# Transformer decoder block: self-attention, cross-attention, feed-forward and a second attention

A Trainium2 kernel in raw Bass, and a series of changes to it. Each change is traced through the code, then its result is given.

The 4096 tokens are cut into 16 chunks of 256, and each engine runs its own program over trips `n`, in which the later stages lag `pre` by `MAX_LAG` to `LAST_LAG` trips. In each trip `walk` divides the work into 32 slots and advances generators for the `pre`, `mid`, `cross` and `last` chains, beside the row maxima and scores of self-attention. `sp` moves data between DRAM and SBUF, the PE multiplies into PSUM, the scalar engine does exponentials and copies, the DVE does maxima, residuals and normalisation, and `pool` does bias additions and splits into bf16 parts. Only semaphores order the engines; each loop semaphore starts at `ON = 1` and counts upwards by chunk or by group of heads.

## The inputs

The reference program's inputs, by name, type and shape:

~~~text
x: float32 [4, 1024, 256]
ctx_1024: float32 [4, 154, 256]
L0_xattn_Wq1: float32 [256, 256]
L0_xattn_Wkv1: float32 [256, 512]
L0_xattn_Wo1: float32 [256, 256]
L0_xattn_bo1: float32 [256]
L0_xattn_Wq2: float32 [256, 256]
L0_xattn_Wkv2: float32 [256, 512]
L0_xattn_Wo2: float32 [256, 256]
L0_xattn_bo2: float32 [256]
L0_xattn_Wff1: float32 [256, 2048]
L0_xattn_bff1: float32 [2048]
L0_xattn_Wff2: float32 [1024, 256]
L0_xattn_bff2: float32 [256]
L0_xattn_ln1_s: float32 [256]
L0_xattn_ln1_b: float32 [256]
L0_xattn_ln2_s: float32 [256]
L0_xattn_ln2_b: float32 [256]
L0_xattn_ln3_s: float32 [256]
L0_xattn_ln3_b: float32 [256]
L1_xattn_Wq: float32 [256, 256]
L1_xattn_bq: float32 [256]
L1_xattn_Wk: float32 [256, 256]
L1_xattn_bk: float32 [256]
L1_xattn_Wv: float32 [256, 256]
L1_xattn_bv: float32 [256]
~~~

## The kernel

This version passes the check below. Parts that the changes do not touch are left out, as marked.

~~~python
from contextlib import ExitStack
import concourse.bass as bass
from concourse import mybir
F32 = mybir.dt.float32
BF16 = mybir.dt.bfloat16
ALU = mybir.AluOpType
ACT = mybir.ActivationFunctionType
AX_X = mybir.AxisListType.X
P = 128
B, S, D = 4, 1024, 256
H, DH = 16, 16
KD = D // P
CTX = 154
CT = CTX // 2
NCT = B * 2
CH = 256
TT = CH // P
NCH = B * S // CH
G = 4
W = P // G
NG = B * H // G
QH, QW = 2, 512
KT = S // P
STEPS = QH * KT
SLOTS = 2 * STEPS
NQ = S // P
PAIRS = G * NQ
FF = 4 * D
FM = FF // P
EPS = 1e-5
SCALE = 64 ** -0.5
GELU_A = 1.702
PART_AT = ((0, 1, 2), (2, 1, 0))
STACK = ((0, 1, 0), (1, 2, 2))
ROWS = 6 * DH
SHIFT = 2
MAX_LAG, ATT_LAG, MID_LAG, CROSS_LAG, LAST_LAG = 4, 5, 9, 10, 11
PRE_STEPS, MID_STEPS, CROSS_STEPS, LAST_STEPS = 8, 9, 36, 27
PRE_AT, CROSS_AT, LAST_AT = (1, 3, 24), (0, 0, 24), (1, 1, 32)
CROSS_LOAD, DEN_LOAD, DEN_INV, LAST_LOAD = 26, 25, 27, 29
SUB = 3
MAX_FROM, MAX_OVER, MAX_TURN = 4, 25, 29
def stages(n):
    return (n < NCH,) + tuple(0 <= n - lag < NCH for lag in (MAX_LAG, ATT_LAG, MID_LAG, CROSS_LAG, LAST_LAG))
ON = 1
SEGMENTS = [(0, 4), (4, 6), (6, 8), (8, 10), (10, 12), (12, 16), (16, 20), (20, 22), (22, 24), (24, 26), (26, 27)]
def share(total, slot, at):
    if slot < at[0] or total == 0:
        return 0
    return 1 + min(total - 1, max(0, -(-(total - 1) * (slot + 1 - at[1]) // (at[2] - at[1]))))
def max_tiles(at):
    return min(2 * PAIRS, max(0, -(-2 * PAIRS * (at + 1 - SUB * MAX_FROM) // (SUB * MAX_OVER))))
def xattn_kernel(nc, t, out):
    ctx = ExitStack()
    with ctx:
        def sb(name, shape, dt=F32):
            return ctx.enter_context(nc.sbuf_tensor(name, shape, dt))
        def ps(name, shape):
            return ctx.enter_context(nc.psum_tensor(name, shape, F32))
        def sem(name):
            return ctx.enter_context(nc.semaphore(name))
        parts_s = nc.dram_tensor("parts_s", (2, B * P * 3, KD, S), BF16).ap()
        v_s = nc.dram_tensor("v_s", (B * S, H * W), F32).ap()
        o1_s = nc.dram_tensor("o1_s", (B * H * W, S), F32).ap()
        q2_s = nc.dram_tensor("q2_s", (NCH * P * 3, KD, CH), BF16).ap()
        o2_s = nc.dram_tensor("o2_s", (NCH * H * W, CH), F32).ap()
        k2_s = nc.dram_tensor("k2_s", (P * 3, B, KD * CTX), BF16).ap()
        v2_s = nc.dram_tensor("v2_s", (B * CTX, H * W), F32).ap()
        kp_s = nc.dram_tensor("kp_s", (D, B * CTX), F32).ap()
        vp_s = nc.dram_tensor("vp_s", (B * CTX, D), F32).ap()
# ... lines 71 to 195 left out
        def loop_sem(name):
            loop_sems.append(sem(name))
            return loop_sems[-1]
# ... lines 199 to 214 left out
        a_qkst = loop_sem("pre_parts_stored")
        a_vst = loop_sem("pre_v_stored")
        g_stack = loop_sem("att_stacks_loaded")
        g_mt = loop_sem("att_max_tile")
        g_mx = loop_sem("att_max")
        g_mp = loop_sem("att_max_of_pairs")
        g_mT = loop_sem("att_max_turned")
        g_shi = loop_sem("att_shift_hi")
        g_slo = loop_sem("att_shift_lo")
        g_shl = loop_sem("att_shift_loaded")
        g_s = loop_sem("att_scores")
        g_e = loop_sem("att_exp")
        g_av = loop_sem("att_pv")
        g_o = loop_sem("att_o_copied")
        g_ost = [loop_sem(f"att_o_stored{i}") for i in range(QH)]
        c_x0 = loop_sem("mid_x_loaded")
        c_in = loop_sem("mid_in_loaded")
        c_kv = loop_sem("cross_ctx_loaded")
        c_xb = [loop_sem(f"post_x_bias{i}") for i in range(3)]
        c_den = [loop_sem(f"post_den_loaded{i}") for i in range(2)]
        c_rd = [loop_sem(f"post_inv_den{i}") for i in range(2)]
        c_inv = [loop_sem(f"post_inv_stored{i}") for i in range(2)]
        c_on = [loop_sem(f"post_o_normed{i}") for i in range(2)]
        c_wo = [loop_sem(f"post_wo{i}") for i in range(2)]
        c_x = [loop_sem(f"post_x{i + 1}") for i in range(3)]
        c_st = [loop_sem(f"post_stats{i}") for i in range(2)]
        c_mv = [loop_sem(f"post_mean_var{i}") for i in range(2)]
        c_ve = [loop_sem(f"post_var_eps{i}") for i in range(2)]
        c_rs = [loop_sem(f"post_rstd{i}") for i in range(2)]
        c_xn = [loop_sem(f"post_normalised{i}") for i in range(2)]
        c_T = [loop_sem(f"post_turned{i}") for i in range(3)]
# ... lines 246 to 285 left out
        def q2_heads(f):
            h0 = 3 * (f % Q2F)
            return f // Q2F, h0, min(3, H - h0)
        def within(v, hi):
            return v if isinstance(v, int) else nc.s_assert_within(
                v, 0, hi, skip_runtime_bounds_check_because="the loops' bounds are fixed by the shapes")
        def run(eng, body, segments):
            for n0, n1 in segments:
                if n1 - n0 <= 2:
                    for n in range(n0, n1):
                        body(n, n % 2, stages(n), stages(n - 1)[2], stages(n + 1))
                    continue
                with eng.Fori(n0 // 2, n1 // 2) as pair:
                    for u in range(2):
                        body(pair * 2 + u, u, stages(n0 + u), stages(n0 + u - 1)[2], stages(n0 + u + 1))
        def walk(n, flags, pre, mid, cross, last, att_work, max_work, tail, loads=lambda slot: None):
            has_pre, has_max, has_att, has_mid, has_cross, has_last = flags
            def pre_mid():
                work = mid(n - MID_LAG, has_pre) if has_mid else iter(())
                for _ in range(2 * has_mid):
                    next(work)
                    yield
                if has_pre:
                    yield from pre(n)
                yield from work
            chains = [
                (last(n - LAST_LAG) if has_last else iter(()), LAST_STEPS * has_last, LAST_AT),
                (cross(n - CROSS_LAG) if has_cross else iter(()), CROSS_STEPS * has_cross, CROSS_AT),
                (pre_mid(), PRE_STEPS * has_pre + MID_STEPS * has_mid, PRE_AT),
            ]
            def advance(i, slot):
                work, total, at = chains[i]
                for _ in range(share(total, slot - 1, at), share(total, slot, at)):
                    next(work)
            for slot in range(SLOTS):
                if has_max:
                    max_work(SUB * slot)
                if has_att:
                    att_work(slot)
                if has_max:
                    max_work(SUB * slot + 1)
                advance(0, slot)
                if has_max:
                    max_work(SUB * slot + 2)
                advance(1, slot)
                advance(2, slot)
                loads(slot)
            tail()
            assert all(next(work, None) is None for work, _, _ in chains)
        block = ctx.enter_context(nc.Block())
        @block.sync
        def _(sp):
            def wt(w):
                return w.rearrange("(k p) n -> p k n", p=P)
            def row(v):
                return v.partition_broadcast(P)
            def load_x(p):
                sp.dma_start(pre_x[:, :, :], t["x"].rearrange("b s d -> (b s) d").rearrange(
                    "(c i p) d -> c p i d", i=TT, p=P)[p]).then_inc(a_x, 16)
            for sem_ in loop_sems:
                sp.sem_inc(sem_, ON)
            load_x(0)
            at = 0
            for name in VECTORS:
                rows = t[name].shape[0] // P
                sp.dma_start(cols_n[at:at + rows, :], t[name].rearrange("(k p) -> k p", p=P)).then_inc(s_load, 16)
                at += rows
            for dst, name in ((wq1, "Wq1"), (wkv1, "Wkv1")):
# ... lines 354 to 368 left out
            def context():
                sp.wait_ge(s_k2hi, 4)
                sp.wait_ge(s_k2mid, 4)
                sp.wait_ge(s_k2lo, 4)
                for i in range(3):
                    sp.dma_start(k2_s.rearrange("(p t) b n -> t p (b n)", t=3)[PART_AT[1][i]],
                                 k2_part[i].rearrange("p b k n -> p (b k n)")).then_inc(s_store, 16)
                sp.wait_ge(s_kpb, 4)
                sp.dma_start(kp_s.rearrange("(k p) n -> p k n", p=P), kp_all[:, :, :]).then_inc(s_store, 16)
                sp.wait_ge(s_v2c, NCT)
                sp.dma_start(v2_s.rearrange("(c p) n -> p c n", p=CT), v2_all).then_inc(s_store, 16)
                sp.wait_ge(s_vpb, NCT)
                sp.dma_start(vp_s.rearrange("(c p) n -> p c n", p=CT), vp_all).then_inc(s_store, 16)
                sp.wait_ge(s_store, 6 * 16)
            def wait(of, count):
                sp.wait_ge(of, count)
                sp.sem_inc(p_sp, 1)
            def pre(p):
                for _ in range(4):
                    yield
# ... lines 389 to 426 left out
                dram, tile = packed(which, rows)
                sp.dma_start(dram, tile).then_inc(c_inv[which], 16)
            def load_sums(dst, rows, done):
                for k in range(KD):
                    sp.dma_start(dst[:, k, :], rows.rearrange("(k h w) s -> k h w s", k=KD, w=W)[k, :, 0:DH, :]
                                 ).then_inc(done, 16)
            def load_inv(dst, rows, done):
                for k in range(KD):
                    sp.dma_start(dst[:, k, :], rows.rearrange("(k h w) s -> k h w s", k=KD, w=W)[
                        k, :, DH:DH + 1, :].to_broadcast([P // DH, DH, CH])).then_inc(done, 16)
            def mid(o, has_pre):
                b, c = within(o // (S // CH), B - 1), o % (S // CH)
                wait(c_q2, ON + o)
                wait(c_x[0], ON + o)
                sp.dma_start(x0[:, :, :], t["x"].rearrange("b s d -> (b s) d").rearrange(
                    "(c i p) d -> c p i d", i=TT, p=P)[o]).then_inc(c_x0, 16)
                for i in range(QH):
                    wait(g_ost[i], ON + (o // (S // CH) + 1) * (H // G) * 16)
                rows = o1_s.rearrange("(b r) (c s) -> b c r s", b=B, s=CH)[b, c]
                load_den(0, rows)
                load_sums(oT, rows, c_in)
                yield
                wait(c_rd[0], ON + o + 1)
                store_inv(0, rows)
                yield
                wait(c_inv[0], ON + (o + 1) * 16)
                load_inv(den, rows, c_in)
                for _ in range(MID_STEPS - 3):
                    yield
                wait(c_q2lo, ON + o + 1)
                sp.dma_start(q2_s.rearrange("(o p t) k s -> o p (t k s)", p=P, t=3)[o],
                             q2_parts[:, :, :].rearrange("p t n -> p (t n)")).then_inc(c_q2st, 16)
                yield
            def load_cross(o):
# ... lines 461 to 476 left out
                sp.dma_start(v2[:, :, :], v2_s.rearrange("(b a p) n -> b p a n", b=B, p=CT)[b]).then_inc(c_kv, 16)
            def cross(o):
                for _ in range(14):
                    yield
                wait(c_slo, ON + o + 1)
                for row_, part in ((ROWS, sh2_hi), (ROWS + 1, sh2_lo)):
                    sp.dma_start(q2st[row_:row_ + 1, :, :].rearrange("a h (i p) -> a (h i) p", i=TT),
                                 part[:, :]).then_inc(c_shl, 16)
                for _ in range(11):
                    yield
                store_o2(o, 0)
                for _ in range(10):
                    yield
                store_o2(o, 1)
                yield
# ... lines 492 to 495 left out
            def o2_rows(o):
                return o2_s.rearrange("(o r) s -> o r s", o=NCH)[o]
# ... lines 498 to 515 left out
            def last(o):
                for _ in range(LAST_STEPS - 1):
                    yield
                wait(c_out, ON + (o + 1) * 2)
                sp.dma_start(out.rearrange("b s d -> (b s) d").rearrange(
                    "(c i p) d -> c p i d", i=TT, p=P)[o], xb[:, :, :]).then_inc(c_outst, 16)
                yield
            def body(n, u, flags, att_before, after):
                has_max, has_att = flags[1:3]
                grp, m = n - ATT_LAG, n - MAX_LAG
                def store_o(group, qh):
                    wait(g_o, ON + group * QH + qh + 1)
                    sp.dma_start(o1_s.rearrange("(m p) (q s) -> m q p s", p=P, q=QH)[group, qh],
                                 o_sb[:, qh, :]).then_inc(g_ost[qh], 16)
                if has_max:
                    load_stacks(m, u)
                if att_before:
                    store_o(grp - 1, 1)
                def max_work(at):
                    if at == SUB * MAX_TURN:
                        wait(g_slo, ON + m + 1)
                        for row_, part in ((ROWS, sh_hi), (ROWS + 1, sh_lo)):
                            sp.dma_start(qst[u][row_:row_ + 1, :, :].rearrange("a j (q p) -> a (j q) p", p=P),
                                         part[:, :]).then_inc(g_shl, 16)
                def att_work(slot):
                    if slot == SLOTS // 2 + 2:
                        store_o(grp, 0)
                def loads(slot):
                    if after[4] and slot == CROSS_LOAD:
                        load_cross(n + 1 - CROSS_LAG)
                    if after[5]:
                        for at, step in ((DEN_LOAD, load_last_den), (DEN_INV, store_last_inv),
                                         (LAST_LOAD, load_last), (SLOTS - 1, load_last_inv)):
                            if slot == at:
                                step(n + 1 - LAST_LAG)
                walk(n, flags, pre, mid, cross, last, att_work, max_work, lambda: None, loads)
# ... lines 552 to 556 left out
        def _(pool):
            nc.gpsimd.memset(ident[:, :], 0.0).then_inc(s_const, 1)
            pool.wait_ge(s_const, 1)
            nc.gpsimd.affine_select(out=ident[:, :], in_=ident[:, :], compare_op=ALU.not_equal, fill=1.0, base=0,
                                    pattern=[[-1, P]], channel_multiplier=1).then_inc(s_const, 1)
            nc.gpsimd.memset(neghalf[:, :], -0.5).then_inc(s_const, 1)
            v = v_sb[:, :, :, :]
            nc.gpsimd.memset(v, 0.0).then_inc(s_const, 1)
            pool.wait_ge(s_const, 4)
            nc.gpsimd.memset(v[:, :, :, DH:DH + 1], 1.0).then_inc(s_const, 1)
            def context():
                nc.gpsimd.memset(v2_all, 0.0).then_inc(s_zero, 1)
                pool.wait_ge(s_zero, 1)
                nc.gpsimd.memset(v2_all.rearrange("p c (h w) -> p (c h) w", w=W)[:, :, DH:DH + 1], 1.0).then_inc(s_zero, 1)
                pool.wait_ge(s_cols, 1)
                nc.gpsimd.tensor_scalar(b_tanh[:, :], bff1[:, FM:2 * FM], GELU_A / 2, 0.0, ALU.mult, ALU.add).then_inc(s_bias, 1)
                nc.gpsimd.tensor_scalar(b_half[:, :], bff1[:, FM:2 * FM], 0.5, 0.0, ALU.mult, ALU.add).then_inc(s_bias, 1)
                for f in range(4):
                    k, bs = f // 2, slice((f % 2) * B // 2, (f % 2 + 1) * B // 2)
                    pool.wait_ge(s_k2rest, f + 1)
                    nc.gpsimd.tensor_copy(k2_part[1][:, bs, k, :], k2_rest[:, f % 2, :, :]).then_inc(s_k2mid, 1)
                    pool.wait_ge(s_k2mid, f + 1)
                    nc.gpsimd.tensor_tensor(k2_part[2][:, bs, k, :], k2_rest[:, f % 2, :, :],
                                            k2_part[1][:, bs, k, :], ALU.subtract).then_inc(s_k2lo, 1)
            def rstd(mean_var, var_eps, rstd_, ready, eps_done, done, count):
                pool.wait_ge(ready, ON + count * 2)
                pool.sem_inc(p_pool, 1)
                nc.gpsimd.tensor_scalar(var_eps[:, :], mean_var[:, :, 1], EPS, 0.0, ALU.add, ALU.add).then_inc(eps_done, 1)
                pool.wait_ge(eps_done, ON + count)
                nc.gpsimd.tensor_tensor(rstd_[:, :], var_eps[:, :], neghalf[:, :], ALU.pow).then_inc(done, 1)
            def parts(x, part, at, copied, hi_ready, rest_ready, mid_ready, lo_ready, count):
                hi, mid, lo = [part[:, i, :] for i in at]
                pool.wait_ge(hi_ready, ON + count)
                pool.wait_ge(copied, ON + count)
                nc.gpsimd.tensor_tensor(x[:, :], x[:, :], hi, ALU.subtract).then_inc(rest_ready, 1)
                pool.wait_ge(rest_ready, ON + count)
                pool.sem_inc(p_pool, 1)
                nc.gpsimd.tensor_copy(mid, x[:, :]).then_inc(mid_ready, 1)
                pool.wait_ge(mid_ready, ON + count)
                nc.gpsimd.tensor_tensor(lo, x[:, :], mid, ALU.subtract).then_inc(lo_ready, 1)
            def pre(p):
                yield
                rstd(pre_mv, pre_ve, pre_rs, a_mv, a_ve, a_rs, p + 1)
                for _ in range(3):
                    yield
                pool.wait_ge(a_qkst, ON + p * 32)
                for i in range(2):
                    parts(qk_f[i], qk_parts[i], PART_AT[i], a_f[i], a_hi[i], a_rest[i], a_mid[i], a_lo[i], p + 1)
                    yield
                for _ in range(2):
                    yield
            def add_bias(dst, x, bias, done):
                for i in range(TT):
                    last = nc.gpsimd.tensor_tensor(dst[:, i, :], x[:, i, :], bias[:, :], ALU.add)
                last.then_inc(done, 1)
            def mid(o, has_pre):
                yield
                pool.wait_ge(c_x0, ON + (o + 1) * 16)
                add_bias(x0, x0, bo1, c_xb[0])
                for _ in range(3):
                    yield
                rstd(mv[0], ve[0], rs[0], c_mv[0], c_ve[0], c_rs[0], o + 1)
                for _ in range(3):
                    yield
                pool.wait_ge(c_q2st, ON + o * 16)
                parts(q2_f, q2_parts, PART_AT[0], c_q2f, c_q2hi, c_q2rest, c_q2mid, c_q2lo, o + 1)
                yield
                yield
            def cross(o):
                for _ in range(CROSS_STEPS):
                    yield
            def last_by(u):
                def last(o):
                    pool.wait_ge(c_outst, ON + o * 16)
                    add_bias(xb, x1[u], bo2, c_xb[1])
                    for _ in range(4):
                        yield
                    rstd(mv[1], ve[1], rs[1], c_mv[1], c_ve[1], c_rs[1], o + 1)
                    yield
                    pool.wait_ge(c_x[1], ON + o + 1)
                    add_bias(xb, x2, bff2, c_xb[2])
                    for _ in range(LAST_STEPS - 5):
                        yield
                return last
            def body(n, u, flags, att_before, after):
                walk(n, flags, pre, mid, cross, last_by(1 - u), lambda slot: None, lambda at: None, lambda: None)
            run(pool, body, SEGMENTS[:1])
            context()
            run(pool, body, SEGMENTS[1:])
        @block.scalar
        def _(act):
            act.wait_ge(s_colT, 1)
            nc.scalar.copy(cols[:, :], ps_o[:, 0:2 * FM + 8 * KD]).then_inc(s_cols, 1)
            act.wait_ge(s_cols, 1)
            act.wait_ge(s_const, 5)
            def context():
                for c in range(NCT):
                    act.wait_ge(s_ct, c + 1)
                    for k in range(KD):
                        copied = nc.scalar.copy(ctxT[k][:, c * CT:(c + 1) * CT], ps_w[c % 3][:, k * P:k * P + CT])
                    copied.then_inc(s_ctT, 1)
# ... lines 658 to 676 left out
            def affine(dst, src, layer, done):
                for k in range(KD):
                    nc.scalar.activation(dst[:, k, :], src[:, k * CH:(k + 1) * CH], ACT.Identity,
                                         scale=ln_s[:, layer, k:k + 1], bias=ln_b[:, layer, k:k + 1]).then_inc(done, 1)
            def pre(p):
                for _ in range(3):
                    yield
# ... lines 684 to 698 left out
                yield
            def mid(o, has_pre):
                for _ in range(6):
                    yield
                act.wait_ge(c_T[0], ON + o + 1)
                affine(oT, ps_pre, 1, c_y[0])
                yield
                act.wait_ge(c_q2, ON + o + 1)
                act.wait_ge(c_q2lo, ON + o)
                act.wait_ge(c_q2st, ON + o * 16)
                nc.scalar.copy(q2_parts[:, PART_AT[0][0], :], ps_pre[:, :]).then_inc(c_q2hi, 1)
                nc.scalar.copy(q2_f[:, :], ps_pre[:, :]).then_inc(c_q2f, 1)
                yield
                yield
            def cross_by(spare):
                def cross(o):
                    for _ in range(16):
                        yield
                    for h in range(H):
                        act.wait_ge(c_s, ON + o * H + h + 1)
                        act.wait_ge(c_av, ON + o * 4 + max(0, h // G - 1))
                        nc.scalar.activation(probs2[:, h % 8, :], cross_banks[spare][h % 2][0:CT, :], ACT.Exp,
                                             scale=SCALE).then_inc(c_e, 1)
# ... lines 722 to 730 left out
                return cross
            def last_by(spare):
                def last(o):
                    for _ in range(6):
                        yield
                    act.wait_ge(c_T[1], ON + o + 1)
                    affine(den2, ps_last, 2, c_y[1])
                    yield
                    for m in range(FM):
                        bank = last_banks[spare][m % 2]
                        act.wait_ge(c_f1, ON + o * FM + m + 1)
                        act.wait_ge(c_h, ON + o * FM + max(0, m - 1))
                        nc.scalar.activation(th[:, m % 2, :], bank[:, CH:2 * CH], ACT.Tanh, scale=GELU_A / 2,
                                             bias=b_tanh[:, m:m + 1]).then_inc(c_th, 1)
                        nc.scalar.activation(gb[:, m % 2, :], bank[:, CH:2 * CH], ACT.Identity, scale=0.5,
                                             bias=b_half[:, m:m + 1]).then_inc(c_gb, 1)
                        yield
                    for _ in range(5):
                        yield
                    act.wait_ge(c_T[2], ON + o + 1)
                    nc.scalar.copy(den2[:, :, :].rearrange("p k s -> p (k s)"), ps_last[:, :]).then_inc(c_y[2], 1)
                    yield
                    act.wait_ge(c_qp, ON + o + 1)
                    for k in range(KD):
                        nc.scalar.activation(oT2[:, k, :], ps_last[:, k * CH:(k + 1) * CH], ACT.Identity,
                                             bias=bql[:, k:k + 1]).then_inc(c_qpb, 1)
                    yield
                    yield
                    act.wait_ge(c_nm3, ON + o + 1)
                    for i in range(TT):
                        nc.scalar.activation(p3[:, i, :], ps_last[:, i * CH:i * CH + CTX], ACT.Exp,
                                             bias=nm3[:, i:i + 1], accum_out=sum3[:, i:i + 1]).then_inc(c_e3, 1)
                    yield
                    act.wait_ge(c_pT, ON + o + 1)
                    nc.scalar.copy(p3T[:, :, :].rearrange("p a s -> p (a s)"), ps_last[0:CT, :]).then_inc(c_pTc, 1)
                    yield
                    yield
                    yield
                return last
            def body(n, u, flags, att_before, after):
                grp = n - ATT_LAG
                def exp_tile(c, j):
                    act.wait_ge(g_s, ON + grp * 64 + c * G + j + 1)
                    act.wait_ge(g_av, ON + grp * STEPS + max(0, c - 1))
                    nc.scalar.activation(probs[:, c % 2, j, :], ps_s[j % 2][:, :], ACT.Exp, scale=SCALE).then_inc(g_e, 1)
                def o_copy(qh):
                    act.wait_ge(g_av, ON + grp * STEPS + (qh + 1) * KT)
                    act.wait_ge(g_ost[qh], ON + grp * 16)
                    nc.scalar.copy(o_sb[:, qh, :], ps_o[:, :]).then_inc(g_o, 1)
                def att_work(slot):
                    c, pair = divmod(slot, 2)
                    exp_tile(c, 2 * pair)
                    exp_tile(c, 2 * pair + 1)
                    if slot == SLOTS // 2:
                        o_copy(0)
                def tail():
                    if flags[2]:
                        o_copy(1)
                walk(n, flags, pre, mid, cross_by(not flags[2]), last_by(not flags[2]), att_work, lambda at: None, tail)
# ... lines 790 to 793 left out
        def _(dve):
            for tile in (kst[0], kst[1], k2st):
                nc.vector.memset(tile[ROWS:ROWS + SHIFT, :, :], 1.0).then_inc(s_ones, 1)
            def context():
                dve.wait_ge(s_load2, N_REST * 16)
                dve.wait_ge(s_cols, 1)
                half = B * CTX // 2
                for f in range(4):
                    k, bs = f // 2, slice((f % 2) * B // 2, (f % 2 + 1) * B // 2)
                    dve.wait_ge(s_k2hi, f + 1)
                    if f >= 2:
                        dve.wait_ge(s_k2lo, f - 1)
                    nc.vector.tensor_tensor(k2_rest[:, f % 2, :, :], ps_s[f % 2][:, 0:half].rearrange(
                        "p (b n) -> p b n", n=CTX), k2_part[0][:, bs, k, :], ALU.subtract).then_inc(s_k2rest, 1)
                for c in range(NCT):
                    dve.wait_ge(s_v2c, c + 1)
                    nc.vector.tensor_tensor(vp_all[:, c, :], ps_w[c % 3][0:CT, D:2 * D], bvl[0:CT, :],
                                            ALU.add).then_inc(s_vpb, 1)
# ... lines 812 to 818 left out
            def normalise(dst, x, mean_var, rstd_, done):
                for i in range(TT):
                    nc.vector.tensor_scalar(dst[:, i, :], x[:, i, :], mean_var[:, i, 0:1], rstd_[:, i:i + 1],
                                            ALU.subtract, ALU.mult).then_inc(done, 1)
            def pre(p):
                yield
                dve.wait_ge(a_x, ON + (p + 1) * 16)
# ... lines 826 to 831 left out
            def invert(which, o):
                dve.wait_ge(c_den[which], ON + (o + 1) * 16)
                nc.vector.reciprocal(den_c[which][:, :], den_c[which][:, :]).then_inc(c_rd[which], 1)
            def norm_o(which, sums, invs):
                o_flat = sums[:, :, :].rearrange("p k s -> p (k s)")
                nc.vector.tensor_tensor(o_flat, o_flat, invs[:, :, :].rearrange("p k s -> p (k s)"),
                                        ALU.mult).then_inc(c_on[which], 1)
            def residual(which, dst, bank, x, o):
                dve.wait_ge(c_xb[which], ON + o + 1)
                nc.vector.tensor_tensor(dst[:, :, :].rearrange("p i d -> p (i d)"), bank[:, :],
                                        x[:, :, :].rearrange("p i d -> p (i d)"), ALU.add).then_inc(c_x[which], 1)
                dve.wait_ge(c_x[which], ON + o + 1)
            def mid_by(u, has_last):
                def mid(o, has_pre):
                    yield
                    invert(0, o)
                    yield
                    yield
                    dve.wait_ge(c_in, ON + (o + 1) * 64)
                    norm_o(0, oT, den)
                    yield
                    dve.wait_ge(c_wo[0], ON + o + 1)
                    if has_last:
                        dve.wait_ge(c_xb[1], ON + o - LAST_LAG + MID_LAG + 1)
                    residual(0, x1[u], ps_pre, x0, o)
                    stats(x1[u], st[0], mv[0], c_st[0], c_mv[0], o * 2)
                    yield
                    dve.wait_ge(c_rs[0], ON + o + 1)
                    normalise(den_rows, x1[u], mv[0], rs[0], c_xn[0])
                    for _ in range(4):
                        yield
                return mid
            def cross_by(spare):
                def cross(o):
                    yield
                    for f in range(2 * Q2F):
                        i, h0, nh = q2_heads(f)
                        dve.wait_ge(c_mt, ON + o * 2 * Q2F + f + 1)
                        nc.vector.tensor_reduce(mx2[:, h0:h0 + nh, i], cross_banks[spare][f % 2][:, 0:nh * CTX].rearrange(
                            "p (h n) -> p h n", h=nh), AX_X, ALU.max).then_inc(c_mx, 1)
                        yield
                    dve.wait_ge(c_mT, ON + o + 1)
                    negative(ps_cross[0:H * TT, 0:P], sh2_hi, sh2_lo, c_shi, c_slo, o + 1)
                    for _ in range(CROSS_STEPS - 13):
                        yield
                return cross
            def last_by(spare):
                def last(o):
                    for _ in range(3):
                        yield
                    dve.wait_ge(c_o2, ON + (o + 1) * 96)
                    norm_o(1, oT2, den2)
                    yield
                    dve.wait_ge(c_wo[1], ON + o + 1)
                    residual(1, x2, ps_last, xb, o)
                    stats(x2, st[1], mv[1], c_st[1], c_mv[1], o * 2)
                    yield
                    dve.wait_ge(c_rs[1], ON + o + 1)
                    normalise(oT2_rows, x2, mv[1], rs[1], c_xn[1])
                    yield
                    yield
                    for m in range(FM):
                        dve.wait_ge(c_th, ON + o * FM + m + 1)
                        dve.wait_ge(c_gb, ON + o * FM + m + 1)
                        nc.vector.scalar_tensor_tensor(th[:, m % 2, :], th[:, m % 2, :], 1.0, gb[:, m % 2, :],
                                                       ALU.add, ALU.mult).then_inc(c_gt, 1)
                        dve.wait_ge(c_gt, ON + o * FM + m + 1)
                        nc.vector.scalar_tensor_tensor(hT[:, m, :], last_banks[spare][m % 2][:, 0:CH], bff1[:, m:m + 1],
                                                       th[:, m % 2, :], ALU.add, ALU.mult).then_inc(c_h, 1)
                        yield
                    for _ in range(4):
                        yield
                    dve.wait_ge(c_f2, ON + o + 1)
                    residual(2, x2, ps_last, xb, o)
                    yield
                    yield
                    yield
                    dve.wait_ge(c_s3, ON + o + 1)
                    nc.vector.tensor_reduce(mx3[:, :], ps_last[:, :].rearrange("p (i n) -> p i n", i=TT)[:, :, 0:CTX],
                                            AX_X, ALU.max).then_inc(c_mx3, 1)
                    dve.wait_ge(c_mx3, ON + o + 1)
                    nc.vector.tensor_scalar(nm3[:, :], mx3[:, :], -1.0, None, ALU.mult).then_inc(c_nm3, 1)
                    yield
                    dve.wait_ge(c_e3, ON + (o + 1) * TT)
                    nc.vector.reciprocal(inv3[:, :], sum3[:, :]).then_inc(c_inv3, 1)
                    yield
                    yield
                    dve.wait_ge(c_inv3, ON + o + 1)
                    dve.wait_ge(c_av3, ON + o + 1)
                    for i in range(TT):
                        nc.vector.scalar_tensor_tensor(xb[:, i, :], ps_last[:, i * D:(i + 1) * D], inv3[:, i:i + 1],
                                                       x2[:, i, :], ALU.mult, ALU.add).then_inc(c_out, 1)
                    yield
                    yield
                return last
            def negative(src, hi, lo, hi_done, lo_done, count):
                nc.vector.tensor_scalar(hi[:, :], src, -1.0, None, ALU.mult).then_inc(hi_done, 1)
                dve.wait_ge(hi_done, ON + count)
                nc.vector.scalar_tensor_tensor(lo[:, :], src, -1.0, hi[:, :], ALU.mult, ALU.subtract).then_inc(lo_done, 1)
            def body(n, u, flags, att_before, after):
                m = n - MAX_LAG
                def max_work(at):
                    for i in range(max_tiles(at - 1), max_tiles(at)):
                        dve.wait_ge(g_mt, ON + m * 2 * PAIRS + i + 1)
                        nc.vector.tensor_reduce(mxh[:, i // 2, i % 2:i % 2 + 1], ps_max[i % 2][:, :], AX_X,
                                                ALU.max).then_inc(g_mx, 1)
                    if at == SUB * MAX_TURN - 1:
                        dve.wait_ge(g_mx, ON + (m + 1) * 2 * PAIRS)
                        nc.vector.tensor_reduce(mxq[:, :], mxh[:, :, :], AX_X, ALU.max).then_inc(g_mp, 1)
                    if at == SUB * MAX_TURN:
                        dve.wait_ge(g_mT, ON + m + 1)
                        dve.wait_ge(g_shl, ON + m * 32)
                        negative(ps_max[0][0:PAIRS, 0:P], sh_hi, sh_lo, g_shi, g_slo, m + 1)
                def inverses(slot):
                    if after[5] and slot == DEN_INV:
                        invert(1, n + 1 - LAST_LAG)
                walk(n, flags, pre, mid_by(1 - u, flags[5]), cross_by(not flags[2]), last_by(not flags[2]),
                     lambda slot: None, max_work, lambda: None, inverses)
            run(dve, body, SEGMENTS[:1])
            context()
            run(dve, body, SEGMENTS[1:])
        @block.tensor
        def _(pe):
            mm = nc.tensor.matmul
            pe.wait_ge(s_load, N_FIRST * 16)
            pe.wait_ge(s_const, 2)
            nc.tensor.transpose(ps_o[:, 0:2 * FM + 8 * KD], cols_n, ident[0:2 * FM + 8 * KD, 0:2 * FM + 8 * KD]
                                ).then_inc(s_colT, 1)
            pe.wait_ge(s_const, 5)
            def context():
                pe.wait_ge(s_load2, N_REST * 16)
                for c in range(NCT):
                    if c >= 3:
# ... lines 965 to 1023 left out
            def pre_by(has_mid):
                def pre(p):
                    for _ in range(3):
                        yield
# ... lines 1028 to 1043 left out
                return pre
            def mid(o, has_pre):
                for _ in range(3):
                    yield
                if has_pre:
                    pe.wait_ge(a_vc, ON + o + MID_LAG + 1)
                pe.wait_ge(c_q2f, ON + o)
                pe.wait_ge(c_on[0], ON + o + 1)
                project_rows(ps_pre, oT, wo1).then_inc(c_wo[0], 1)
                yield
                yield
                yield
                pe.wait_ge(c_xn[0], ON + (o + 1) * 2)
                turn(ps_pre, den_rows).then_inc(c_T[0], 1)
                yield
                pe.wait_ge(c_y[0], ON + (o + 1) * 2)
                project(ps_pre, wq2, oT).then_inc(c_q2, 1)
                yield
                yield
            def cross_by(spare):
                def cross(o):
                    yield
                    for f in range(2 * Q2F):
# ... lines 1067 to 1109 left out
                return cross
            def last_by(spare):
                def last(o):
                    for _ in range(3):
# ... lines 1114 to 1173 left out
                return last
            def body(n, u, flags, att_before, after):
                grp, m = n - ATT_LAG, n - MAX_LAG
                def max_work(at):
                    qs, ks = qst[u], kst[u]
                    for i in range(max_tiles(at - 1), max_tiles(at)):
                        j, q, k = i // 2 // NQ, i // 2 % NQ, i % 2
                        if i == 0:
                            pe.wait_ge(g_stack, ON + (m + 1) * 9 * 16)
                            pe.wait_ge(g_slo, ON + m)
                        pe.wait_ge(g_mx, ON + m * 2 * PAIRS + max(0, i - 1))
                        mm(ps_max[i % 2][:, :], qs[0:ROWS, j, q * P:(q + 1) * P],
                           ks[0:ROWS, j, k * 512:(k + 1) * 512], start=True, stop=True).then_inc(g_mt, 1)
                    if at == SUB * MAX_TURN:
                        pe.wait_ge(g_mp, ON + m + 1)
                        nc.tensor.transpose(ps_max[0][0:PAIRS, 0:P], mxq[:, :], ident[:, :]).then_inc(g_mT, 1)
                def scores(c, j):
                    qh, kt = divmod(c, KT)
                    if c == 0 and j == 0:
                        pe.wait_ge(g_shl, ON + (grp + 1) * 32)
                    pe.wait_ge(g_e, ON + grp * 64 + max(0, c * G + j - 1))
                    mm(ps_s[j % 2][:, :], kst[1 - u][:, j, kt * P:(kt + 1) * P],
                       qst[1 - u][:, j, qh * QW:(qh + 1) * QW], start=True, stop=True).then_inc(g_s, 1)
                def values(c):
                    qh, kt = divmod(c, KT)
                    pe.wait_ge(g_e, ON + grp * 64 + (c + 1) * G)
                    if kt == 0:
                        pe.wait_ge(g_o, ON + grp * QH + qh)
                    for j in range(G):
                        last = mm(ps_o[j * W:(j + 1) * W, :], vg[1 - u][:, kt, j * W:(j + 1) * W],
                                  probs[:, c % 2, j, :], start=(kt == 0), stop=(kt == KT - 1),
                                  tile_position=(0, j * W))
                    last.then_inc(g_av, 1)
                def att_work(slot):
                    c, pair = divmod(slot, 2)
                    scores(c, 2 * pair)
                    scores(c, 2 * pair + 1)
                    if pair == 0 and c > 0:
                        values(c - 1)
                def tail():
                    if flags[2]:
                        values(STEPS - 1)
                walk(n, flags, pre_by(flags[3]), mid, cross_by(not flags[2]), last_by(not flags[2]), att_work, max_work, tail)
# ... lines 1217 to 1219 left out
VECTORS = ["L0_xattn_bff1"] + [f"L0_xattn_ln{i + 1}_{c}" for c in "sb" for i in range(3)] + [
    "L1_xattn_bq", "L1_xattn_bk"]
N_FIRST = len(VECTORS) + 2
N_REST = 14
_INS = ["x", "ctx_1024"] + ["L0_xattn_" + s for s in (
# ... lines 1225 to 1227 left out
def kernel(**inputs):
# ... lines 1229 to 1234 left out
    for name in _INS:
        a = _np.ascontiguousarray(inputs[name])
        arrays[f"in_{name}_dram"] = a
        tensors[name] = nc.dram_tensor(f"in_{name}_dram", a.shape, _mybir.dt.from_np(a.dtype),
                                       kind="ExternalInput").ap()
    out = nc.dram_tensor("out_dram", (B, S, D), _mybir.dt.from_np(_np.dtype("float32")), kind="ExternalOutput").ap()
# ... lines 1241 to 1244 left out
~~~

## The check

Each version is built for the chip and then run in the instruction-level simulator with its race detector on. The run must end, and the outputs must be finite and agree with the reference within bounds. A version can fail by a data race (a PSUM bank conflict among them), a semaphore race, a deadlock, NaN or inf, wrong values, a read of memory that it has not written, or a refusal by the build. The simulator fills memory that was never written with NaN and refuses most reads of bytes that still belong to an earlier tile.

## Change 1, to the kernel above

~~~diff
--- before.py
+++ after.py
@@ -877,10 +877,11 @@
                 return cross
             def last_by(spare):
                 def last(o):
-                    for _ in range(3):
-                        yield
+                    yield
+                    yield
                     dve.wait_ge(c_o2, ON + (o + 1) * 96)
                     norm_o(1, oT2, den2)
+                    yield
                     yield
                     dve.wait_ge(c_wo[1], ON + o + 1)
                     residual(1, x2, ps_last, xb, o)
~~~

In the DVE's `last` generator the wait on `c_o2` and `norm_o(1, oT2, den2)` move one step earlier, and a step is added after them. Two things are to be checked: whether every load counted by `c_o2` can complete without work that the DVE does after the moved wait, and whether `last` still yields `LAST_STEPS` times with `residual(1, x2, ps_last, xb, o)` in its former step.

On `sp`, `loads` issues the steps for this chunk with `n + 1 - LAST_LAG`, at slots 25, 27, 29 and 31 of the trip before `last(o)` runs. The DVE's part in them, `invert(1, n + 1 - LAST_LAG)`, stands at slot 27 of that earlier trip. With `LAST_AT = (1, 1, 32)`, `share` gives 3 steps by slot 2 and 4 by slot 3, so the wait moves from slot 3 to slot 2.

The DVE work that now follows it is cross steps 5 and 6 of slot 2, the reduces for f = 3 and 4; `max_tiles(10)` is 0, and `pre_mid` has no step there. Those reduces serve chunk `o + 1`, while `cross` went through chunk `o` one trip earlier. The wait therefore needs nothing behind it, and `norm_o` still follows the full 96.

Before `residual(1, x2, ps_last, xb, o)` stand two yields, one after `norm_o` and one more: four, where it was three plus one. The residual stays in step 5, and the generator still yields 5 + 2 + 8 + 4 + 3 + 1 + 2 + 2 = 27 times.

Verdict: it passes the check.

Result: the version passed the check.

## Change 2, to the kernel above

~~~diff
--- before.py
+++ after.py
@@ -36,10 +36,11 @@
 SHIFT = 2
 MAX_LAG, ATT_LAG, MID_LAG, CROSS_LAG, LAST_LAG = 4, 5, 9, 10, 11
 PRE_STEPS, MID_STEPS, CROSS_STEPS, LAST_STEPS = 8, 9, 36, 27
-PRE_AT, CROSS_AT, LAST_AT = (1, 3, 24), (0, 0, 24), (1, 1, 32)
+PRE_AT, CROSS_AT, LAST_AT = (1, 5, 22), (0, 0, 24), (1, 1, 32)
 CROSS_LOAD, DEN_LOAD, DEN_INV, LAST_LOAD = 26, 25, 27, 29
 SUB = 3
-MAX_FROM, MAX_OVER, MAX_TURN = 4, 25, 29
+MAX_FROM, MAX_MID, MAX_END, MAX_TURN = 4, 14, 29, 29
+MAX_EARLY = 21
 def stages(n):
     return (n < NCH,) + tuple(0 <= n - lag < NCH for lag in (MAX_LAG, ATT_LAG, MID_LAG, CROSS_LAG, LAST_LAG))
 ON = 1
@@ -49,7 +50,11 @@
         return 0
     return 1 + min(total - 1, max(0, -(-(total - 1) * (slot + 1 - at[1]) // (at[2] - at[1]))))
 def max_tiles(at):
-    return min(2 * PAIRS, max(0, -(-2 * PAIRS * (at + 1 - SUB * MAX_FROM) // (SUB * MAX_OVER))))
+    place = at + 1 - SUB * MAX_FROM
+    early, late = SUB * (MAX_MID - MAX_FROM), SUB * (MAX_END - MAX_MID)
+    if place <= early:
+        return max(0, -(-MAX_EARLY * place // early))
+    return min(2 * PAIRS, MAX_EARLY - (MAX_EARLY - 2 * PAIRS) * (place - early) // late)
 def xattn_kernel(nc, t, out):
     ctx = ExitStack()
     with ctx:
@@ -298,7 +303,8 @@
                 with eng.Fori(n0 // 2, n1 // 2) as pair:
                     for u in range(2):
                         body(pair * 2 + u, u, stages(n0 + u), stages(n0 + u - 1)[2], stages(n0 + u + 1))
-        def walk(n, flags, pre, mid, cross, last, att_work, max_work, tail, loads=lambda slot: None):
+        def walk(n, flags, pre, mid, cross, last, att_work, max_work, tail, loads=lambda slot: None,
+                 late_last=False):
             has_pre, has_max, has_att, has_mid, has_cross, has_last = flags
             def pre_mid():
                 work = mid(n - MID_LAG, has_pre) if has_mid else iter(())
@@ -313,23 +319,26 @@
                 (cross(n - CROSS_LAG) if has_cross else iter(()), CROSS_STEPS * has_cross, CROSS_AT),
                 (pre_mid(), PRE_STEPS * has_pre + MID_STEPS * has_mid, PRE_AT),
             ]
-            def advance(i, slot):
+            def advance(i, slot, place=0, places=1):
                 work, total, at = chains[i]
-                for _ in range(share(total, slot - 1, at), share(total, slot, at)):
+                at = [x * places for x in at]
+                now = slot * places + place
+                for _ in range(share(total, now - 1, at), share(total, now, at)):
                     next(work)
             for slot in range(SLOTS):
-                if has_max:
-                    max_work(SUB * slot)
-                if has_att:
-                    att_work(slot)
-                if has_max:
-                    max_work(SUB * slot + 1)
-                advance(0, slot)
-                if has_max:
-                    max_work(SUB * slot + 2)
-                advance(1, slot)
-                advance(2, slot)
-                loads(slot)
+                for place in range(SUB):
+                    if has_max:
+                        max_work(SUB * slot + place)
+                    if place == 0 and has_att:
+                        att_work(slot)
+                    if place == 1 and not late_last:
+                        advance(0, slot)
+                    if place == 2:
+                        advance(2, slot)
+                        if late_last:
+                            advance(0, slot)
+                        loads(slot)
+                    advance(1, slot, place, SUB)
             tail()
             assert all(next(work, None) is None for work, _, _ in chains)
         block = ctx.enter_context(nc.Block())
@@ -639,7 +648,8 @@
                         yield
                 return last
             def body(n, u, flags, att_before, after):
-                walk(n, flags, pre, mid, cross, last_by(1 - u), lambda slot: None, lambda at: None, lambda: None)
+                walk(n, flags, pre, mid, cross, last_by(1 - u), lambda slot: None, lambda at: None, lambda: None,
+                     late_last=True)
             run(pool, body, SEGMENTS[:1])
             context()
             run(pool, body, SEGMENTS[1:])
@@ -946,7 +956,7 @@
                     if after[5] and slot == DEN_INV:
                         invert(1, n + 1 - LAST_LAG)
                 walk(n, flags, pre, mid_by(1 - u, flags[5]), cross_by(not flags[2]), last_by(not flags[2]),
-                     lambda slot: None, max_work, lambda: None, inverses)
+                     lambda slot: None, max_work, lambda: None, inverses, late_last=True)
             run(dve, body, SEGMENTS[:1])
             context()
             run(dve, body, SEGMENTS[1:])
~~~

`walk` advances the cross chain in thirds of a slot, `pool` and `dve` run the last chain after pre/mid, `PRE_AT` changes, and `max_tiles` gets two rates. Two things are to be checked: whether the engines' new program orders leave every wait reachable without a cycle, and whether `max_tiles` rises to exactly `2 * PAIRS` before the reduce into `mxq` at `SUB * MAX_TURN - 1`.

At trip 11, the first with `has_last`, `last` takes chunk 0 and `cross` chunk 1. `share(36, now, [0, 0, 72])` is 6 at `now` = 9 and 7 at 10, so cross step 7 lies in slot 3, place 1. After one empty step it is f = 5. Step 4 of `last` also lies in slot 3: the PE takes it in place 1 ahead of `advance(1, ...)`, the DVE, with `late_last`, in place 2.

The PE's `last` idles three steps. Its first product, counted by `c_wo[1]` and left out above, needs, as the one in `mid` does, what `norm_o` finishes, here `oT2`, so it halts until `c_on[1]` goes from 1 to 2, with cross tile 5 behind it. The DVE's 1 + `2 * Q2F` + 23 steps make 36, so `Q2F` is 6 and `c_mt` stands at 1 + 12 + 5 = 18. In place 1 the DVE waits for 19; `norm_o` follows in place 2. Each engine holds what the other needs.

`max_tiles(86)` has place 75: 21 + 43 × 45 / 45 = 64, which is `2 * PAIRS`, before the reduce into `mxq`. That place holds; the kernel deadlocks at the first.

Verdict: it deadlocks.

Result: the version deadlocked.

~~~text
DeadlockException: Deadlock detected!
simulate(): machine quiescent with 11 timeline(s) still parked — deadlock:
  Core 0: DVE waits for PE, PE waits for DVE.
  The program has branches, so an instruction said to be still to come may never run.
  Core 0: DVE is stuck at I-9259 (TensorReduce, kernel.py:880): post_max_tile (Sem207) is 18 and must be >= 19. PE I-14929 (Matmult, kernel.py:1085) would add 1, but comes 5 instructions after I-14923, where PE is stuck; 126 more instructions would add to it.
  Core 0: PE is stuck at I-14923 (EventSemaphore, just before kernel.py:1031): post_o_normed1 (Sem177) is 1 and must be >= 2. DVE I-9261 (TensorTensor, kernel.py:847) would add 1, but comes 1 instruction after I-9259, where DVE is stuck; 11 more instructions would add to it.
[cut]
~~~

## Change 3, to the kernel above

~~~diff
--- before.py
+++ after.py
@@ -227,7 +227,6 @@
         g_av = loop_sem("att_pv")
         g_o = loop_sem("att_o_copied")
         g_ost = [loop_sem(f"att_o_stored{i}") for i in range(QH)]
-        c_x0 = loop_sem("mid_x_loaded")
         c_in = loop_sem("mid_in_loaded")
         c_kv = loop_sem("cross_ctx_loaded")
         c_xb = [loop_sem(f"post_x_bias{i}") for i in range(3)]
@@ -439,7 +438,7 @@
                 wait(c_q2, ON + o)
                 wait(c_x[0], ON + o)
                 sp.dma_start(x0[:, :, :], t["x"].rearrange("b s d -> (b s) d").rearrange(
-                    "(c i p) d -> c p i d", i=TT, p=P)[o]).then_inc(c_x0, 16)
+                    "(c i p) d -> c p i d", i=TT, p=P)[o]).then_inc(c_in, 16)
                 for i in range(QH):
                     wait(g_ost[i], ON + (o // (S // CH) + 1) * (H // G) * 16)
                 rows = o1_s.rearrange("(b r) (c s) -> b c r s", b=B, s=CH)[b, c]
@@ -611,7 +610,7 @@
                 last.then_inc(done, 1)
             def mid(o, has_pre):
                 yield
-                pool.wait_ge(c_x0, ON + (o + 1) * 16)
+                pool.wait_ge(c_in, ON + (o + 1) * 80)
                 add_bias(x0, x0, bo1, c_xb[0])
                 for _ in range(3):
                     yield
@@ -847,7 +846,7 @@
                     invert(0, o)
                     yield
                     yield
-                    dve.wait_ge(c_in, ON + (o + 1) * 64)
+                    dve.wait_ge(c_in, ON + (o + 1) * 80)
                     norm_o(0, oT, den)
                     yield
                     dve.wait_ge(c_wo[0], ON + o + 1)
~~~

The semaphore `c_x0` is removed, the load of `x0` increments `c_in` instead, and `pool` and the DVE wait for 80 per round. Two things are to be checked: whether the DMAs on `c_in` add exactly 80 per round, and whether all of them can complete without work that `pool` does after its wait before `add_bias`, given where `walk` places `pre`.

Per round `sp` adds 16 for `x0`, 2 × 16 from `load_sums` and 2 × 16 from `load_inv` to `c_in`. That is 80, so the waits for `ON + (o + 1) * 80` match the count.

`pre_mid` runs two steps of `mid`, then all of `pre`, then the rest of `mid`. On `sp`, step 1 adds 48, and `load_inv` with the last 32 is in step 3, behind `pre`. On `pool` the wait is in step 2, ahead of `pre`. Trip 9 is the first with `mid`, and it also has `pre(9)`: `pool` needs 81 and `c_in` can reach only 1 + 48 = 49.

Behind that wait stand `pool`'s `rstd(pre_mv, pre_ve, pre_rs, ...)` and both `parts` calls of round 9. The normalised rows need `pre_rs`, and the stores counted by `a_qkst` need `qk_parts`, so `sp`'s `pre(9)`, which serves these products, cannot finish. `sp` thus never reaches `load_inv`: `pool` waits for `sp`, `sp` for what `pool` has yet to make, and the kernel deadlocks.

Verdict: it deadlocks.

Result: the version deadlocked.

~~~text
DeadlockException: Deadlock detected!
simulate(): machine quiescent with 45 timeline(s) still parked — deadlock:
  core 0 I-14060: parked on DeviceAcquire { device: Engine { engine: PE, component: WAIT_STAGE }, role: OTHER, parts: DeviceParts { mask: 65535, mode: 0 } }
  core 0 I-14060: parked on SemWait { wait: SyncWait { sync_type: semaphore, id: 152, ant_name: Some("att_max"), wait_mode: sem_ge_imm, wait_value: Some(330), wait_reg: None }, receive_overhead_ns: 29 }
  core 0 I-14062: parked on DeviceAcquire { device: Engine { engine: PE, component: WAIT_STAGE }, role: OTHER, parts: DeviceParts { mask: 65535, mode: 0 } }
  core 0 I-14064: parked on DeviceAcquire { device: Engine { engine: PE, component: WAIT_STAGE }, role: OTHER, parts: DeviceParts { mask: 65535, mode: 0 } }
[cut]
~~~

## Change 4, to the kernel above

~~~diff
--- before.py
+++ after.py
@@ -847,7 +847,7 @@
                     invert(0, o)
                     yield
                     yield
-                    dve.wait_ge(c_in, ON + (o + 1) * 64)
+                    dve.wait_ge(c_in, ON + (o + 1) * 80)
                     norm_o(0, oT, den)
                     yield
                     dve.wait_ge(c_wo[0], ON + o + 1)
~~~

The DVE's wait on `c_in` before `norm_o(0, oT, den)` in `mid` asks for 80 per round where it asked for 64. Two things are to be checked: whether the increments that `sp` makes on `c_in` can reach `ON + (o + 1) * 80` in every round without work behind this wait, and whether the wait covers all loads of `oT` and `den` that `norm_o` reads.

In `sp`'s `mid`, `load_sums(oT, rows, c_in)` makes `KD` = 2 DMAs and `load_inv(den, rows, c_in)` two more, each adding 16; the load of `x0` counts on `c_x0`. A round adds 64. In trip 9, with `o` = 0, `c_in` goes from 1 to 65, and the DVE asks for 81.

The next increments are `load_sums` of round 1, in trip 10. Before leaving trip 9, `sp` must pass `wait(c_q2lo, ON + o + 1)`, which asks for 2. `pool` gives that increment in `parts(q2_f, q2_parts, ...)`, after `c_q2f` from the scalar engine. The scalar engine first waits for `c_q2`, which the PE increments only after `pe.wait_ge(c_on[0], ON + o + 1)`. `c_on[0]` is raised by `norm_o`, right behind the DVE's wait. The circle runs DVE, `sp`, `pool`, scalar engine, PE and back to the DVE.

As for coverage, 65 already means that both loads of `oT` and both of `den` have landed in full, so the 16 above it guard no load of this round. No engine in the circle can move, and the kernel deadlocks.

Verdict: it deadlocks.

Result: the version deadlocked.

~~~text
DeadlockException: Deadlock detected!
simulate(): machine quiescent with 38 timeline(s) still parked — deadlock:
  core 0 I-14186: parked on DeviceAcquire { device: Engine { engine: PE, component: WAIT_STAGE }, role: OTHER, parts: DeviceParts { mask: 65535, mode: 0 } }
  core 0 I-14186: parked on SemWait { wait: SyncWait { sync_type: semaphore, id: 176, ant_name: Some("post_o_normed0"), wait_mode: sem_ge_imm, wait_value: Some(2), wait_reg: None }, receive_overhead_ns: 29 }
  core 0 I-14187: parked on DeviceAcquire { device: Engine { engine: PE, component: WAIT_STAGE }, role: OTHER, parts: DeviceParts { mask: 65535, mode: 0 } }
  core 0 I-14188: parked on DeviceAcquire { device: Engine { engine: PE, component: WAIT_STAGE }, role: OTHER, parts: DeviceParts { mask: 65535, mode: 0 } }
[cut]
~~~
